# A change to a kernel

A Trainium2 kernel in raw Bass. Each change is traced through the code before it is run; then its result is given, and at the end why.

## The kernel

This version passes the check below. Parts that the changes do not touch are left out, as marked.

~~~python
from contextlib import ExitStack
import numpy as np
import concourse.bass as bass
from concourse import mybir
F32 = mybir.dt.float32
BF16 = mybir.dt.bfloat16
F32R = mybir.dt.float32r
I32 = mybir.dt.int32
U32 = mybir.dt.uint32
U8 = mybir.dt.uint8
ALU = mybir.AluOpType
ACT = mybir.ActivationFunctionType
AX = mybir.AxisListType
P = 128
B, S, D = 16, 256, 256
NCTX, DC = 120, 192
LANES = S // P
TILES = B * LANES
DK = D // P
# ... lines 20 to 31 left out
        self.sem, self.base = sem, 0
    def count(self, n):
        return self.base + n + 1
class Chain:
    def __init__(self, eng, sem):
        self.eng, self.sem, self.n = eng, sem, 0
# ... lines 38 to 44 left out
    def link(self, instruction):
        self.n += 1
        instruction.then_inc(self.sem, 1)
        self.eng.wait_ge(self.sem, self.n)
# ... lines 49 to 52 left out
        held, held_for_one = ctx.enter_context(ExitStack()), ctx.enter_context(ExitStack())
        held_long = ctx.enter_context(ExitStack())
        for lifetime, stage in stages:
# ... lines 56 to 70 left out
class Whole:
    def __init__(self, nc, io, out, ctx):
        self.nc, self.io, self.out = nc, io, out
        self.x_res = ctx.enter_context(nc.sbuf_tensor("x_res", [P, TILES + 1, D], F32))
        self.ident = ctx.enter_context(nc.sbuf_tensor("ident", [P, P], F32))
# ... lines 76 to 84 left out
        self.held = {}
        self.ctx = ctx
        self.chains = {e: ctx.enter_context(nc.semaphore(f"{e}_chain")) for e in ("dve", "pool", "act")}
    def counter(self, name):
        if name not in self.counters:
            self.counters[name] = Counter(self.ctx.enter_context(self.nc.semaphore(name)))
        return self.counters[name]
    def lane(self, s):
        return self.psum[:, 4 * s:4 * s + 4, :]
# ... lines 94 to 103 left out
        w.counter(name).base = HEAD_START
# ... lines 105 to 111 left out
            sp.dma_start(w.ident[:, :], w.io["ident"]).then_inc(first_loaded.sem, 16)
# ... lines 113 to 122 left out
def layernorm_rstd(pool, w, chain, u, s):
    pool.wait_ge(w.counter("stats_ready").sem, w.counter("stats_ready").count(u))
    chain.link(pool.tensor_tensor(w.rstd[:, s:s + 1], w.mean_var[:, s, 1:2], w.eps[:, 0:1], ALU.add))
    pool.tensor_tensor(w.rstd[:, s:s + 1], w.rstd[:, s:s + 1], w.neg_half[:, 0:1],
                       ALU.pow).then_inc(w.counter("rstd_ready").sem, 1)
# ... lines 128 to 133 left out
        last = pe.transpose(bank[:, k * P:(k + 1) * P], xn[:, k * P:(k + 1) * P], ident)
# ... lines 135 to 137 left out
STATE_AT = {name: n for n, name in enumerate(STATE_PARTS)}
HALF_D = D // 2
SPARE = 4 * B * NCTX
def place_states(nc, w, ctx):
    w.held["states"] = ctx.enter_context(nc.sbuf_tensor("ssm_states", [P, len(STATE_PARTS), HALF_D], F32))
def place_powers(nc, w, ctx):
    w.held["powers"] = ctx.enter_context(nc.sbuf_tensor("powers", [P, DK, TILES * P], F32))
    w.held["spare"] = ctx.enter_context(nc.sbuf_tensor("spare", [P, SPARE], F32))
def state(w, name, upto=None):
    first = STATE_AT[name]
# ... lines 148 to 151 left out
    states, io = w.held["states"], w.io
    dt_loaded, loaded = w.counter("dt_loaded"), w.counter("states_loaded")
# ... lines 154 to 157 left out
    for part in ("a_re", "a_im", "c_re", "c_im"):
# ... lines 159 to 174 left out
    link = chain.link
    loaded, dt_ready = w.counter("states_loaded"), w.counter("dt_ready")
# ... lines 177 to 184 left out
    turn = state(w, "sin")
# ... lines 186 to 195 left out
    link = chain.link
# ... lines 197 to 206 left out
    link = chain.link
# ... lines 208 to 244 left out
def power_table(w, far):
    first = TILES * P // 2 if far else 0
# ... lines 247 to 249 left out
    link = chain.link
# ... lines 251 to 280 left out
def attention_and_int8_stage(nc, w, ctx):
# ... lines 282 to 287 left out
    io = w.io
    def sb(name, shape, dt=F32):
        return ctx.enter_context(nc.sbuf_tensor(f"{tag}_{name}", shape, dt))
# ... lines 291 to 299 left out
    is_low = sb("is_low", [2, 1])
    ones_r = sb("ones_r", [P, P], F32R)
# ... lines 302 to 332 left out
    sig = w.counter
# ... lines 334 to 336 left out
        sig(n) for n in ("ctx_copied", "k_psum", "k_ready", "v_psum", "v_ready"))
# ... lines 338 to 340 left out
    normalised, rows_split = sig("normalised"), sig("rows_split")
# ... lines 342 to 364 left out
    with nc.allow_non_contiguous_dma(reason="rows of a weight for each part"), nc.Block() as block:
# ... lines 366 to 419 left out
        def _(dve):
# ... lines 421 to 423 left out
            def prepare_weight8():
# ... lines 425 to 436 left out
                dve.engine_nop().then_inc(w8_quantised.sem, 1)
# ... lines 438 to 441 left out
            def split_bias_row():
# ... lines 443 to 449 left out
                dve.engine_nop().then_inc(rows_split.sem, 1)
            def turn(t, s, batch, exists):
# ... lines 452 to 463 left out
                if exists(3):
                    dve.wait_ge(scores_psum.sem, scores_psum.count(t + 3))
                    chain.link(dve.tensor_reduce(top[:, :, :], scores, AX.X, ALU.max))
                    dve.tensor_tensor(prob[:, p, :, :, :], scores,
                                      top[:, :, :].unsqueeze(3).to_broadcast(all_keys),
                                      ALU.subtract).then_inc(shifted.sem, 1)
# ... lines 470 to 483 left out
                if exists(3):
# ... lines 485 to 487 left out
                    dve.tensor_tensor(prob[:, p, :, :, :], prob[:, p, :, :, :],
                                      total[:, :, :].unsqueeze(3).to_broadcast(all_keys),
                                      ALU.mult).then_inc(normalised.sem, 1)
                if exists(5):
                    layernorm_apply(dve, w, xn[:, p, :], t + 5, p).then_inc(xn_ready.sem, 1)
                if exists(2):
# ... lines 494 to 496 left out
                    dve.engine_nop().then_inc(x_updated.sem, 1)
# ... lines 498 to 514 left out
        def _(act):
# ... lines 516 to 518 left out
            def turn(t, s, batch, exists):
# ... lines 520 to 552 left out
                if s == 0 and exists(4):
                    act.wait_ge(k_psum.sem, k_psum.count(batch + 2))
# ... lines 555 to 557 left out
                if s == 1 and exists(3):
                    act.wait_ge(v_psum.sem, v_psum.count(batch + 2))
# ... lines 560 to 564 left out
        def _(pe):
# ... lines 566 to 576 left out
            def turn(t, s, batch, exists):
                if exists(3):
                    if s == 1:
                        pe.wait_ge(k_ready.sem, k_ready.count(batch + 2))
# ... lines 581 to 589 left out
                if exists(2):
                    pe.wait_ge(normalised.sem, normalised.count(t + 2))
# ... lines 592 to 598 left out
                if exists(4):
                    pe.wait_ge(xn_ready.sem, xn_ready.count(t + 4))
                    transpose_tile(pe, w, xn[:, s, :], w.psum[:, xn_t_bank, :],
                                   w.ident[:, :]).then_inc(xn_t_psum.sem, 1)
                if exists(0):
                    pe.wait_ge(scaled_ready.sem, scaled_ready.count(t))
                if s == 0 and exists(4):
                    pe.wait_ge(ctx_copied.sem, ctx_copied.count(batch + 2))
# ... lines 607 to 617 left out
                if exists(2):
                    if s == 0:
                        pe.wait_ge(v_ready.sem, v_ready.count(batch + 1))
# ... lines 621 to 667 left out
    rest_loaded.base = 64
# ... lines 669 to 674 left out
def narrow_heads_stage(tag, q_w, k_w, v_w, o_w, o_b, q_b, k_b, v_b):
# ... lines 676 to 680 left out
    pair = rows // dim
    cols = parts * pair
    scale = float(dim) ** -0.5
    def place(nc, w, ctx):
        def sb(name, shape, dt=F32):
            return ctx.enter_context(nc.sbuf_tensor(f"{tag}_{name}", shape, dt))
# ... lines 687 to 694 left out
        w.held[tag] = (wq, wk, wv, wo, rows_2, ctx_t, bq, bk, 16 * 9)
    def issue(sp, w):
        io = w.io
        wq, wk, wv, wo, rows_2, ctx_t, bq, bk, _ = w.held[tag]
        loaded = w.counter(f"{tag}_weights_loaded")
# ... lines 700 to 703 left out
        sp.dma_start(rows_2[:, 0, :], io[o_b].partition_broadcast(2)).then_inc(loaded.sem, 16)
        sp.dma_start(rows_2[:, 1, :], io[v_b].partition_broadcast(2)).then_inc(loaded.sem, 16)
# ... lines 706 to 709 left out
    def stage(nc, w, ctx):
        def sb(name, shape, dt=F32):
            return ctx.enter_context(nc.sbuf_tensor(f"{tag}_{name}", shape, dt))
        wq, wk, wv, wo, rows_2, ctx_t, bq, bk, all_loaded = w.held[tag]
        loaded = w.counter(f"{tag}_weights_loaded")
        rows_high = sb("rows_high", [2, 2, D], F32R)
        row_parts = sb("row_parts", [P, 2, D], F32R)
        is_low = sb("is_low", [2, 1])
        ones_r = sb("ones_r", [P, P], F32R)
# ... lines 719 to 732 left out
        prob = sb("prob", [P, LANES, parts, groups, pair, NCTX])
# ... lines 734 to 736 left out
        sig = w.counter
# ... lines 738 to 747 left out
        out_psum, x_updated = sig("out_psum"), sig("x_updated")
        scores = w.psum[:, 0:groups, 0:cols * NCTX].rearrange("p r (k j) -> p r k j", j=NCTX)
        prob_t_banks = (4, 5, 6, 4)
        q_cols = w.psum[:, 4, 0:inner]
# ... lines 752 to 762 stand in the diff
            for t in range(TILES - 4, TILES):
                turn(t, t % LANES, t // LANES, some(t))
        with nc.Block() as block:
            @block.sync
# ... lines 767 to 769 left out
            def _(pool):
# ... lines 771 to 773 left out
                def turn(t, s, batch, exists):
                    if s == 0:
                        chain.restart_always()
                    if s == 1 and exists(3):
                        if exists(1):
                            pool.wait_ge(v_psum.sem, v_psum.count(batch + 1))
# ... lines 780 to 785 stand in the diff
            def _(dve):
                chain = Chain(dve, w.chains["dve"])
                dve.wait_ge(loaded.sem, all_loaded)
                dve.tensor_scalar(is_low[:, :], w.ident[0:2, 1:2], -1.0, None, ALU.mult)
                dve.memset(row_parts[:, :, :].bitcast(F32), 0.0)
                dve.memset(top[:, :, :], 0.0)
                dve.tensor_copy(ones_r[:, :], w.ones[:, :])
                chain.link(dve.tensor_copy(rows_high[:, :, :], rows_2[:, :, :]))
                dve.scalar_tensor_tensor(row_parts[0:2, :, :], rows_high[:, :, :].bitcast(F32), is_low[:, :],
                                         rows_2[:, :, :], ALU.mult, ALU.add)
                dve.tensor_reduce(mask[:, :], w.ident[:, :].rearrange("p (r a e) -> p a r e", a=pair, e=dim),
                                  AX.XY, ALU.max)
                chain.link(dve.tensor_reduce(is_col[:, :], w.ident[:, :].rearrange("p (r k) -> p k r", k=rows)
                                             [:, 0:cols, :], AX.X, ALU.max))
                dve.tensor_tensor(bk_masked[:, :, :], bk[:, :].unsqueeze(2).to_broadcast([P, parts, pair]),
                                  mask[:, :].unsqueeze(1).to_broadcast([P, parts, pair]), ALU.mult)
# ... lines 802 to 804 left out
                dve.engine_nop().then_inc(tables_ready.sem, 1)
                def turn(t, s, batch, exists):
# ... lines 807 to 831 left out
                turns(dve, turn)
                chain.restart_always()
            @block.scalar
            def _(act):
                act.wait_ge(tables_ready.sem, tables_ready.count(0))
                act.wait_ge(v_cleared.sem, v_cleared.count(0))
                def keep_prob_t(u, r):
# ... lines 839 to 844 stand in the diff
                            keep_prob_t(t + 1, r)
                    if exists(2):
                        act.wait_ge(top_t_psum.sem, top_t_psum.count(t + 2))
                        act.activation(top_t[:, :], top_t_cols, ACT.Copy).then_inc(top_t_ready.sem, 1)
# ... lines 849 to 859 left out
                    if s == 1 and exists(3):
                        act.wait_ge(k_psum.sem, k_psum.count(batch + 2))
                        for m in range(parts):
                            for a in range(pair):
                                last = act.activation(k_t[:, m, a, :], kv_cols[:, m * NCTX:(m + 1) * NCTX],
# ... lines 865 to 870 stand in the diff
                            last = act.activation(q_t[:, m, :], q_cols[:, m * P:(m + 1) * P], ACT.Identity,
                                                  bias=bq[:, m:m + 1])
                        last.then_inc(q_ready.sem, 1)
# ... lines 874 to 877 left out
                    if s == 0 and exists(2):
                        act.wait_ge(v_psum.sem, v_psum.count(batch + 1))
                        for a in range(pair):
                            last = act.activation(
                                v[:, a, :].rearrange("j (g a e) -> j g a e", a=pair, e=dim)[:, :, a, :],
# ... lines 883 to 889 stand in the diff
                pe.wait_ge(tables_ready.sem, tables_ready.count(0))
                def turn(t, s, batch, exists):
                    if exists(2):
                        if s == 0:
                            pe.wait_ge(k_ready.sem, k_ready.count(batch + 1))
# ... lines 895 to 897 left out
                        for m in range(parts):
                            for r in range(groups):
                                here = slice(r * rows, (r + 1) * rows)
                                last = pe.matmul(w.psum[:, r, m * pair * NCTX:(m + 1) * pair * NCTX],
                                                 q_t[here, m, :], k_t[here, m, :, :], start=True, stop=True)
                        last.then_inc(scores_psum.sem, 1)
                    if exists(1):
                        pe.wait_ge(exped.sem, exped.count(t + 1))
                        if s == 1:
                            pe.wait_ge(v_ready.sem, v_ready.count(batch + 1))
# ... lines 908 to 916 left out
                    if s == 1 and exists(3):
                        pe.wait_ge(ctx_copied.sem, ctx_copied.count(batch + 2))
# ... lines 919 to 933 left out
                    if exists(2):
# ... lines 935 to 937 left out
                        pe.transpose(top_t_cols, top[:, :, :], w.ident[:, :]).then_inc(top_t_psum.sem, 1)
                    if exists(3):
                        pe.wait_ge(xn_ready.sem, xn_ready.count(t + 3))
                        transpose_tile(pe, w, xn[:, 1 - s, :], xn_t_cols, w.ident[:, :]).then_inc(xn_t_psum.sem, 1)
# ... lines 942 to 970 left out
                    if exists(1):
                        pe.wait_ge(prob_t_ready.sem, prob_t_ready.count((t + 1) * groups + 3))
                        for m in range(parts):
                            for a in range(pair):
                                for r in range(groups):
                                    here = slice(r * rows, (r + 1) * rows)
                                    first = m * P + r * rows
                                    last = pe.matmul(attn_cols[here, m * P:(m + 1) * P], v[:, a, first:first + rows],
                                                     prob_t[:, r, m * pair + a, :], start=(a == 0),
                                                     stop=(a == pair - 1))
                        pe.wait_ge(share_ready.sem, share_ready.count(t + 1))
                        for m in range(parts):
                            last = pe.transpose(share_cols[:, m * P:(m + 1) * P],
                                                share[:, m * heads // parts:(m + 1) * heads // parts, :], w.ident[:, :])
                        last.then_inc(share_psum.sem, 1)
                turns(pe, turn)
# ... lines 987 to 992 left out
    return place, issue, stage
EXPERTS = 16
PAIRS = EXPERTS // 2
CUTS = 4
# ... lines 997 to 1002 stand in the diff
        for k in range(DK):
# ... lines 1004 to 1023 stand in the diff
    xn_low = sb("xn_low", [P, LANES, DK, P], F32R)
    top = sb("top", [P, LANES])
    e = sb("e", [P, LANES, EXPERTS])
    total = sb("total", [P, LANES])
    best = sb("best", [P, LANES, 8])
    best_at = sb("best_at", [P, LANES, 8], U32)
    at = sb("at", [P, LANES, 2])
    pick = sb("pick", [P, LANES, 2, EXPERTS])
    weight = sb("weight", [P, LANES, EXPERTS])
# ... lines 1033 to 1042 stand in the diff
    gate_psum, shifted, exped = sig("scores_psum"), sig("shifted"), sig("exped")
    weights_ready = sig("inverse_ready")
    expert_psum, gated_ready, gated_used = sig("expert_psum"), sig("gated_ready"), sig("gated_used")
    STATS_AT, NORM_AT, TURN_AT, GATE_AT, SHIFT_AT, EXP_AT, PICK_AT = 0, 0, 2, 3, 3, 4, 4
# ... lines 1047 to 1067 stand in the diff
                    prepare(i * LANES + s + 1, 1 - s)
            chain.restart_always()
# ... lines 1070 to 1076 stand in the diff
                chain.link(dve.tensor_reduce(top[:, s:s + 1], logits, AX.X, ALU.max))
                dve.tensor_scalar(e[:, s, :], logits, top[:, s:s + 1], None, ALU.subtract
                                  ).then_inc(shifted.sem, 1)
            def pick_two(u, s):
# ... lines 1081 to 1086 left out
                for n in range(2):
                    chain.link(dve.tensor_scalar(pick[:, s, n, :], iota[:, :], at[:, s, n:n + 1],
# ... lines 1089 to 1092 left out
            def add_pair(u, s, p):
                n = u * PAIRS + p
                if p > 0:
                    dve.wait_ge(gated_used.sem, gated_used.count(n - 1))
                dve.wait_ge(gated_ready.sem, gated_ready.count(n))
                slot = (s * PAIRS + p) % RING
                chain.link(dve.tensor_tensor(w.x_res[:, u, :], w.x_res[:, u, :], gated[:, slot, 0, :], ALU.add))
# ... lines 1100 to 1120 stand in the diff
                for s in range(LANES):
                    u = i * LANES + s
                    for p in range(PAIRS):
                        add_pair(u, s, p)
# ... lines 1125 to 1134 left out
        def _(act):
            def turned(u, s):
                act.wait_ge(xn_t_psum.sem, xn_t_psum.count(u))
                turned_xn = w.lane(s)[:, 0, 0:D].rearrange("p (k t) -> p k t", t=P)
                act.activation(xn_t[:, s, :, :], turned_xn, ACT.Copy)
                act.activation(xn_high[:, s, :, :], turned_xn, ACT.Copy).then_inc(xn_t_ready.sem, 1)
# ... lines 1141 to 1143 left out
            def gate_pair(u, s, p):
                n = u * PAIRS + p
                local = s * PAIRS + p
                act.wait_ge(expert_psum.sem, expert_psum.count(n))
                back = RING if local >= RING else local % RING + 1
                act.wait_ge(gated_used.sem, gated_used.count(n - back))
                for h in range(2):
                    x = 2 * p + h
                    last = act.activation(gated[:, local % RING, h, :],
                                          w.lane(s)[:, 1 + p % 3, h * D:(h + 1) * D], ACT.Relu,
# ... lines 1154 to 1163 stand in the diff
                    u = i * LANES + s
                    act.wait_ge(weights_ready.sem, weights_ready.count(u))
                    for p in range(PAIRS):
                        gate_pair(u, s, p)
                        if p == TURN_AT:
# ... lines 1169 to 1172 left out
        def _(pe):
            def normalised(u, s):
                pe.wait_ge(xn_ready.sem, xn_ready.count(u))
                transpose_tile(pe, w, xn[:, s, :], w.lane(s)[:, 0, :], w.ident[:, :]).then_inc(xn_t_psum.sem, 1)
            def logits(u, s):
                pe.wait_ge(xn_t_ready.sem, xn_t_ready.count(u))
                for k in range(DK):
# ... lines 1180 to 1217 stand in the diff
    chunk = 4 * NCTX
    chunks = B // 4
    KEYS = B * NCTX
    KT = KEYS // P
# ... lines 1222 to 1228 left out
    io = w.io
    def sb(name, shape, dt=F32):
        return ctx.enter_context(nc.sbuf_tensor(f"global_{name}", shape, dt))
# ... lines 1232 to 1251 left out
    sig = w.counter
    loaded, bout_loaded = sig("weights_loaded"), sig("bout_loaded")
# ... lines 1254 to 1258 left out
    scores_psum, bias_ready, exped = sig("scores_psum"), sig("shifted"), sig("exped")
    prob_t_psum, high_ready, low_ready = sig("prob_t_psum"), sig("prob_t_high_ready"), sig("prob_t_low_ready")
# ... lines 1261 to 1274 left out
    def looked_back(eng, event, n):
        if n >= 0:
            eng.wait_ge(event.sem, event.count(n))
    with nc.Block() as block:
        @block.sync
        def _(sp):
# ... lines 1281 to 1287 left out
            sp.dma_start(bout[:, :], io["L2_xattn_bout"].partition_broadcast(P)).then_inc(bout_loaded.sem, 16)
# ... lines 1289 to 1303 left out
        def _(dve):
# ... lines 1305 to 1317 left out
            for i in range(B):
                if i + 2 < B:
                    measure(i + 2)
                if i in KEYS_BEHIND:
# ... lines 1322 to 1324 left out
                    dve.tensor_tensor(k_low[:, keys], w.psum[:, c, 0:chunk], k_high[:, keys].bitcast(F32),
                                      ALU.subtract).then_inc(k_ready.sem, 1)
                if i == QUERIES_BEHIND:
                    looked_back(dve, q_high_ready, 0)
                    dve.tensor_tensor(q_low[:, 0, :], w.psum[:, 7, :], q_high[:, 0, :].bitcast(F32),
                                      ALU.subtract).then_inc(q_ready.sem, 1)
# ... lines 1331 to 1357 left out
        def _(pe):
            for i in range(B):
# ... lines 1360 to 1367 left out
                if i in KEYS_BEHIND:
                    c = KEYS_BEHIND[i]
                    if c == 0:
                        pe.wait_ge(loaded.sem, loaded.base + 16)
                        pe.wait_ge(kv_loaded.sem, kv_loaded.base + 32)
# ... lines 1373 to 1376 left out
                if i == QUERIES_BEHIND:
                    pe.wait_ge(wq_loaded.sem, wq_loaded.base + 16)
# ... lines 1379 to 1389 left out
    with nc.Block() as block:
        @block.sync
        def _(sp):
            for h in range(heads):
                part = slice(h * dim, (h + 1) * dim)
# ... lines 1395 to 1403 left out
                sp.dma_start(wo[:, :], io["L2_xattn_Wout"][part, :]).then_inc(wo_loaded.sem, 16)
# ... lines 1405 to 1424 left out
        def _(dve):
            chain = Chain(dve, w.chains["dve"])
            def low(dst, psum, high, high_is_ready, n, ready):
                dve.wait_ge(high_is_ready.sem, high_is_ready.count(n))
                dve.tensor_tensor(dst, psum, high.bitcast(F32), ALU.subtract).then_inc(ready.sem, 1)
            def maximum(n, j):
# ... lines 1431 to 1435 left out
                dve.tensor_scalar(bias[:, j % 2:j % 2 + 1], bias[:, j % 2:j % 2 + 1], -scale, None,
                                  ALU.mult).then_inc(bias_ready.sem, 1)
# ... lines 1438 to 1449 left out
            def sums(n, t):
                dve.wait_ge(exped.sem, exped.count((n * QT + QT) * chunks - 1))
                chain.link(dve.tensor_reduce(inverse[:, t % 2, :], part_sum[:, t % 2, :, :], AX.X, ALU.add))
                chain.link(dve.reciprocal(inverse[:, t % 2, :], inverse[:, t % 2, :]))
# ... lines 1454 to 1461 left out
            def head(h, first, last):
                chain.restart_always()
                for t in range(QUADS):
                    n = h * QUADS + t
                    before, after = not (first and t == 0), not (last and t == LAST)
                    turns_head = t == LAST and after
                    for j in range(QT):
                        if turns_head and j == 0:
                            for c in range(chunks):
# ... lines 1471 to 1480 stand in the diff
                            if k == 2 and before:
                                if first and t == 1:
                                    dve.wait_ge(bias_added.sem, bias_added.count(0))
# ... lines 1484 to 1503 left out
        def _(act):
# ... lines 1505 to 1518 left out
            def exponential(n, par, j, c):
                if c == 0:
                    act.wait_ge(bias_ready.sem, bias_ready.count(n * QT + j))
# ... lines 1522 to 1561 left out
        def _(pe):
            pe.wait_ge(loaded.sem, loaded.base + 16)
# ... lines 1564 to 1568 left out
            def keys(h, c, free):
                if c == 0:
                    pe.wait_ge(kv_loaded.sem, kv_loaded.base + 32 * h + 32)
# ... lines 1572 to 1588 left out
            def scores(n, par, j, new_keys=None, fresh=False):
# ... lines 1590 to 1592 left out
                for c in range(chunks):
# ... lines 1594 to 1597 left out
                    part = slice(c * chunk, (c + 1) * chunk)
                    three_passes(w.psum[:, c, 0:chunk], (q_high[:, par, tokens], q_low[:, par, tokens]),
                                 (k_high[:, part], k_low[:, part])).then_inc(scores_psum.sem, 1)
# ... lines 1601 to 1615 left out
            def head(h, first, last):
                for t in range(QUADS):
# ... lines 1618 to 1620 left out
                    for j in range(QT):
# ... lines 1622 to 1636 left out
                        if j == 2 and not (last and t >= LAST - 1):
# ... lines 1638 to 1643 left out
                            if t == LAST - 1:
                                pe.wait_ge(wq_loaded.sem, wq_loaded.base + 16 * h + 32)
                            queries(n + 2, (t + 2) % QUADS)
                        for k in shares[j]:
                            if t == 0 and k % 4 == 0:
                                pe.wait_ge(v_ready.sem, v_ready.count(h * QT + k // 4))
                            pe.wait_ge(low_ready.sem, low_ready.count(n * KT + k))
# ... lines 1651 to 1672 left out
                    if t == 0:
                        pe.wait_ge(wo_loaded.sem, wo_loaded.base + 16 * h + 16)
# ... lines 1675 to 1695 left out
SPARE_AT = {"transform": (0, 2560), "weight": (2560, 3072), "bias": (3072, 3328), "tables": (3328, 7424)}
def spare(w, name):
    first, end = SPARE_AT[name]
    return w.held["spare"][:, first:end]
def issue_ternary(sp, w):
    loaded, transform_loaded = w.counter("ternary_loaded"), w.counter("transform_loaded")
    sp.dma_start(spare(w, "weight").bitcast(I32).rearrange("p (k n) -> p k n", k=DK),
                 w.io["ternary_t"].rearrange("(k p) n -> p k n", p=P)).then_inc(loaded.sem, 16)
    sp.dma_start(spare(w, "bias"), w.io["L2_ffn_bias"].partition_broadcast(P)).then_inc(loaded.sem, 16)
    sp.dma_start(spare(w, "transform")[0:B_PARTS * SEQ_A].rearrange("p (b n) -> p b n", b=B_STEPS),
                 w.io["lag_transform"]).then_inc(transform_loaded.sem, 16)
def ternary_and_spectrum_stage(nc, w, ctx):
    io = w.io
    def sb(name, shape, dt=F32):
        return ctx.enter_context(nc.sbuf_tensor(f"ternary_{name}", shape, dt))
# ... lines 1711 to 1727 left out
    sig = w.counter
    scale_loaded, loaded, transform_loaded = sig("act_scale_loaded"), sig("ternary_loaded"), sig("transform_loaded")
# ... lines 1730 to 1741 left out
    with nc.allow_non_contiguous_dma(reason="biases by partition"), nc.Block() as block:
        @block.sync
        def _(sp):
            sp.dma_start(act_scale[:, :], io["act_scale"].partition_broadcast(P)).then_inc(scale_loaded.sem, 16)
# ... lines 1746 to 1852 left out
        def _(pe):
# ... lines 1854 to 1871 left out
            for t in range(FIRST, B):
# ... lines 1873 to 1882 left out
                if 0 <= t + 2 < B:
# ... lines 1884 to 1887 left out
                    bank = w.psum[:, turned_bank[p], 0:D].bitcast(BF16)
# ... lines 1889 to 1913 left out
def place_selective(nc, w, ctx):
    def keep(name, shape, dt=F32):
        return ctx.enter_context(nc.sbuf_tensor(f"sel_{name}", shape, dt))
# ... lines 1917 to 1928 left out
    held, io = w.held["selective"], w.io
    loaded, late = w.counter("selective_loaded"), w.counter("late_weights_loaded")
# ... lines 1931 to 1937 left out
    sp.dma_start(held["gate"][:, :], io["mod_gate"].partition_broadcast(P)).then_inc(loaded.sem, 16)
# ... lines 1939 to 1948 left out
def selective_stage(nc, w, ctx):
# ... lines 1950 to 1953 left out
    held = w.held["selective"]
    wq, wk, wv, bias_rows, rows = (held[n] for n in ("wq", "wk", "wv", "bias_rows", "rows"))
    gate, w1, b1, w2, forward, backward = (held[n] for n in ("gate", "w1", "b1", "w2", "forward", "backward"))
    text_u8, vision_u8, ctx_t, g_ffn, b_ffn = (held[n] for n in ("text_u8", "vision_u8", "ctx_t", "g_ffn", "b_ffn"))
    def sb(name, shape, dt=F32):
        return ctx.enter_context(nc.sbuf_tensor(f"sel_{name}", shape, dt))
    powers = w.held["powers"]
    room = [[powers[:, k, :], 0] for k in range(2)] + [[w.held["spare"][:, :], 0]]
    def reused(n, shape):
        size = int(np.prod(shape[1:]))
        whole, first = room[n]
# ... lines 1965 to 1971 left out
    is_low = sb("is_low", [2, 1])
    ones_r = sb("ones_r", [P, P], F32R)
# ... lines 1974 to 2007 left out
    sig = w.counter
    loaded, late_loaded = sig("selective_loaded"), sig("late_weights_loaded")
# ... lines 2010 to 2033 left out
        _, mean_var, r, offset = norms[half]
# ... lines 2035 to 2040 left out
        _, mean_var, r, _ = norms["a"]
# ... lines 2042 to 2048 left out
    with nc.Block() as block:
# ... lines 2050 to 2335 left out
        def _(pe):
# ... lines 2337 to 2369 left out
            def iteration(M, T, F, now, done):
# ... lines 2371 to 2426 left out
                if T:
                    i, p = T
                    need(pe, "q_ready", i)
                    for odd in range(2):
                        if odd:
                            need(pe, "scores_half", i)
                        for s in range(LANES):
                            for hd in (odd, 2 + odd):
                                part = slice(hd * dim, (hd + 1) * dim)
# ... lines 2436 to 2496 left out
    film_loaded.base = all_film_loaded
def chosen_attention_stage(nc, w, ctx):
    experts, slots, hp, rotate = 8, 32, 128, 64
# ... lines 2500 to 2502 left out
    io = w.io
    N = B * slots
    def sb(name, shape, dt=F32):
        return ctx.enter_context(nc.sbuf_tensor(f"cho_{name}", shape, dt))
# ... lines 2507 to 2516 left out
    iota = sb("iota", [P, slots])
# ... lines 2518 to 2541 left out
    sig = w.counter
# ... lines 2543 to 2560 left out
    with nc.Block() as block:
# ... lines 2562 to 2566 left out
            sp.dma_start(iota[:, :], io["iota"][1:1 + slots].partition_broadcast(P)).then_inc(of_tables.sem, 16)
# ... lines 2568 to 2602 left out
        def _(dve):
# ... lines 2604 to 2615 left out
            def choose():
# ... lines 2617 to 2619 left out
                dve.engine_nop().then_inc(sig(stepped).sem, 1)
# ... lines 2621 to 2625 left out
                dve.engine_nop().then_inc(sig(stepped).sem, 1)
                need(dve, turned, 1)
                link(dve.tensor_copy(chosen_t[:, :, :], w.psum[:, 1, 0:S].rearrange("p (l x) -> p l x", l=LANES)))
                dve.engine_nop().then_inc(sig(stepped).sem, 1)
# ... lines 2630 to 2641 left out
            def turn_heads(e):
                base = 3 * (e % 2)
# ... lines 2644 to 2652 left out
                dve.engine_nop().then_inc(sig("qkv_kept").sem, 1)
            def shift_scores(i):
# ... lines 2655 to 2659 left out
                dve.tensor_tensor(masked[:, :, :], masked[:, :, :], top[:, :].unsqueeze(2).to_broadcast(in_group),
                                  ALU.subtract).then_inc(sig("shifted").sem, 1)
            def weight_hot(i):
                need(dve, "hot_t_psum", i - 1)
                link(one_hot(i, hot))
                dve.tensor_tensor(hot, hot, score_t[:, :, of_batch(i)].unsqueeze(3).to_broadcast(places),
                                  ALU.mult).then_inc(sig("gated_ready").sem, 1)
            def normalise(i):
                need(dve, "exped", i)
                link(dve.reciprocal(total[:, :], total[:, :]))
                dve.tensor_tensor(masked[:, :, :], masked[:, :, :], total[:, :].unsqueeze(2).to_broadcast([P, GROUPS, P]),
                                  ALU.mult).then_inc(sig("normalised").sem, 1)
# ... lines 2672 to 2676 left out
            for i in range(B):
                measure(i)
                if i == 0:
                    link(dve.memset(wr_wide[:, :, :], 0.0))
                    dve.wait_ge(of_gate.sem, 16)
                    dve.tensor_copy(wr_wide[:, :, P - experts:P], wr[:, :, :]).then_inc(sig("tables_ready").sem, 1)
            dve.wait_ge(of_tables.sem, of_tables.base + 16 * 5)
# ... lines 2684 to 2709 left out
        def _(act):
# ... lines 2711 to 2745 left out
            for e in range(experts):
                base = 3 * (e % 2)
# ... lines 2748 to 2773 left out
        def _(pe):
            def gate(i):
                need(pe, "xn_t_ready", i)
                first = P - experts - i * experts
# ... lines 2778 to 2817 left out
            pe.wait_ge(of_tables.sem, of_tables.base + 16 * 5)
# ... lines 2819 to 2833 left out
            pe.wait_ge(of_weights.sem, of_weights.base + 16 * 3)
# ... lines 2835 to 2837 left out
            for e in range(experts):
                base = 3 * (e % 2)
# ... lines 2840 to 2849 left out
            for i in range(B):
# ... lines 2851 to 2874 left out
                for g, _ in groups:
                    for x in range(HALF):
                        rows = slice(x * slots, (x + 1) * slots)
# ... lines 2878 to 2882 left out
    w.advance(**{name: experts for name in per_expert})
    w.advance(**{name: 1 for name in single})
    w.advance(half_swapped=2 * experts, choice_step=3, choice_turned=3)
place_narrow_heads, issue_narrow_heads, narrow_heads = narrow_heads_stage(
    "self1", "L1_xattn_w_q", "L1_xattn_w_k", "L1_xattn_w_v", "L1_xattn_w_o", "L1_xattn_b_o", "L1_xattn_b_q",
    "L1_xattn_b_k", "L1_xattn_b_v")
# ... lines 2889 to 2897 stand in the diff
    ("hold long", place_selective),
    ("compute", ternary_and_spectrum_stage),
    ("last of long", selective_stage),
    ("compute", chosen_attention_stage),
]
def shape_tables():
    turn = 2.0 * np.pi / FREQ
# ... lines 2905 to 2908 left out
    last = np.cos(np.pi * t)
# ... lines 2910 to 2953 left out
    for part in ("A_re", "A_im", "C_re", "C_im"):
# ... lines 2955 to 2963 left out
    arrays, io = {}, {}
    for name, a in lay_out(inputs).items():
        arrays[f"in_{name}"] = a
        io[name] = nc.dram_tensor(f"in_{name}", a.shape, mybir.dt.from_np(a.dtype), kind="ExternalInput").ap()
# ... lines 2968 to 2971 left out
~~~

## The check

Each version is built for the chip and then run in the instruction-level simulator with its race detector on. The run must end, and the outputs must be finite and agree with the reference within bounds. A version can fail by a data race, a semaphore race, a deadlock, NaN or inf, wrong values, a read of memory that it has not written, or a refusal by the build. The simulator fills memory that was never written with NaN and refuses most reads of bytes that still belong to an earlier tile. The race detector takes semaphore waits and drains, with what follows from them, as order. Queue order serves between TensorE's matmuls and transposes, except in the row-tile case below; on another engine it does not order a compute instruction's write after an earlier compute instruction's read, whatever the distance. It also counts as data races, when nothing orders them, two engines on one PSUM bank and 32-partition quadrant, reads included; two matmuls from different row tiles of one tiling mode into one bank and quadrant; and two Pool instructions in which different Q7 cores both read or both write the same 16 partitions, the cores being counted from each operand's start partition. A wait on an engine's compute instruction covers its earlier compute instructions. Most reads of SBUF or PSUM bytes last written under another tensor's name are refused, padding included.

## Change 1, to the kernel above

~~~diff
--- before.py
+++ after.py
@@ -752,11 +752,13 @@
         xn_t_cols, kv_cols = w.psum[:, 5, 0:D], w.psum[:, 5, D:2 * D]
         top_t_cols, out_cols = w.psum[:, 6, 0:P], w.psum[:, 6, D:2 * D]
         attn_cols, share_cols = w.psum[:, 7, 0:inner], w.psum[:, 7, inner:2 * inner]
-        def turns(eng, turn):
+        def turns(eng, turn, between=None):
             def some(t):
                 return lambda ahead: 0 <= t + ahead < TILES
             for t in range(-4, 0):
                 turn(t, t % LANES, t // LANES, some(t))
+            if between is not None:
+                between()
             with eng.Fori(0, B - 2) as i:
                 for s in range(LANES):
                     turn(i * LANES + s, s, i, lambda ahead: True)
@@ -780,6 +782,8 @@
                         pool.tensor_copy(ctx_b[:, :, :], ctx_t[:, :, batch + 2, :]).then_inc(ctx_copied.sem, 1)
                     if exists(4):
                         layernorm_rstd(pool, w, chain, t + 4, s)
+                    if s == 0 and exists(0):
+                        low_of_expert(pool, w, batch)
                 turns(pool, turn)
                 chain.restart_always()
             @block.vector
@@ -839,6 +843,9 @@
                     act.wait_ge(prob_t_psum.sem, prob_t_psum.count(u * groups + r))
                     act.activation(prob_t[:, r, :, :], w.psum[0:NCTX, prob_t_banks[r], 0:cols * P]
                                    .rearrange("p (k t) -> p k t", t=P), ACT.Copy).then_inc(prob_t_ready.sem, 1)
+                def weights_of_experts():
+                    for c in range(CUTS):
+                        act.wait_ge(w.counter(f"cut{c}_loaded").sem, 16 * DK)
                 def turn(t, s, batch, exists):
                     if exists(1):
                         for r in range(3):
@@ -865,6 +872,8 @@
                                                       ACT.Identity, bias=bk_masked[:, m, a:a + 1],
                                                       scale=mask[:, a:a + 1])
                         last.then_inc(k_ready.sem, 1)
+                    if s == 0 and exists(0):
+                        high_of_expert(act, w, batch)
                     if exists(3):
                         act.wait_ge(q_psum.sem, q_psum.count(t + 3))
                         for m in range(parts):
@@ -883,7 +892,7 @@
                                 kv_cols[0:NCTX, :].rearrange("j (g a e) -> j g a e", a=pair, e=dim)[:, :, a, :],
                                 ACT.Copy)
                         last.then_inc(v_ready.sem, 1)
-                turns(act, turn)
+                turns(act, turn, weights_of_experts)
             @block.tensor
             def _(pe):
                 pe.wait_ge(loaded.sem, all_loaded)
@@ -997,6 +1006,11 @@
 EC = EXPERTS // CUTS
 def place_experts(nc, w, ctx):
     w.held["experts"] = ctx.enter_context(nc.sbuf_tensor("moe_we", [P, DK, EXPERTS, D], F32))
+def place_expert_parts(nc, w, ctx):
+    def sb(name, shape, dt=F32):
+        return ctx.enter_context(nc.sbuf_tensor(f"moe_{name}", shape, dt))
+    w.held["expert_parts"] = (sb("we_high", [P, DK, EXPERTS, D], F32R), sb("we_low", [P, DK, EXPERTS, D], F32R))
+    w.held["expert_gate"] = (sb("gate", [P, DK, EXPERTS]), sb("iota", [P, EXPERTS]))
 def issue_experts(sp, w):
     we = w.held["experts"]
     for c in range(CUTS):
@@ -1004,20 +1018,30 @@
             sp.dma_start(we[:, k, c * EC:(c + 1) * EC, :],
                          w.io["expert_t"][k * P:(k + 1) * P, c * EC:(c + 1) * EC, :]
                          ).then_inc(w.counter(f"cut{c}_loaded").sem, 16)
+    gate, iota = w.held["expert_gate"]
+    gate_loaded = w.counter("expert_gate_loaded")
+    sp.dma_start(gate[:, :, :], w.io["gate_t"].rearrange("(k p) e -> p k e", p=P)).then_inc(gate_loaded.sem, 16)
+    sp.dma_start(iota[:, :], w.io["iota"][0:EXPERTS].partition_broadcast(P)).then_inc(gate_loaded.sem, 16)
+def high_of_expert(act, w, e):
+    we, (we_high, _) = w.held["experts"], w.held["expert_parts"]
+    act.activation(we_high[:, :, e, :], we[:, :, e, :], ACT.Copy).then_inc(w.counter("we_high_ready").sem, 1)
+def low_of_expert(pool, w, e):
+    we, (we_high, we_low) = w.held["experts"], w.held["expert_parts"]
+    high_ready = w.counter("we_high_ready")
+    pool.wait_ge(high_ready.sem, high_ready.count(e))
+    pool.tensor_tensor(we_low[:, :, e, :], we[:, :, e, :], we_high[:, :, e, :].bitcast(F32), ALU.subtract
+                       ).then_inc(w.counter("we_low_ready").sem, 1)
 def experts_stage(nc, w, ctx):
     io = w.io
     def sb(name, shape, dt=F32):
         return ctx.enter_context(nc.sbuf_tensor(f"moe_{name}", shape, dt))
-    gate = sb("gate", [P, DK, EXPERTS])
-    we = w.held["experts"]
-    we_high = sb("we_high", [P, DK, EXPERTS, D], F32R)
-    we_low = sb("we_low", [P, DK, EXPERTS, D], F32R)
-    be = sb("be", [2, EXPERTS, D])
-    be_high = sb("be_high", [2, EXPERTS, D], F32R)
+    gate, iota = w.held["expert_gate"]
+    we_high, we_low = w.held["expert_parts"]
+    be = sb("be", [2, 2, EC, D])
+    be_high = sb("be_high", [2, EC, D], F32R)
     be_parts = sb("be_parts", [P, EXPERTS, D], F32R)
     ones_r = sb("ones_r", [P, P], F32R)
     is_low = sb("is_low", [2, 1])
-    iota = sb("iota", [P, EXPERTS])
     xn = sb("xn", [P, LANES, D])
     xn_t = sb("xn_t", [P, LANES, DK, P])
     xn_high = sb("xn_high", [P, LANES, DK, P], F32R)
@@ -1033,10 +1057,9 @@
     RING = 3
     gated = sb("gated", [P, RING, 2, D])
     sig = w.counter
-    loaded = sig("weights_loaded")
-    few_loaded = loaded.base + 16 * 4
     cut_loaded = [sig(f"cut{c}_loaded") for c in range(CUTS)]
-    high_ready, low_ready = sig("we_high_ready"), sig("we_low_ready")
+    rows_loaded = 16 * (DK + 2)
+    gate_loaded, low_ready = sig("expert_gate_loaded"), sig("we_low_ready")
     bias_ready, bias_cleared = sig("expert_bias_ready"), sig("expert_bias_cleared")
     xn_ready, xn_t_psum, xn_t_ready = sig("xn_ready"), sig("xn_t_psum"), sig("xn_t_ready")
     parts_ready = sig("xn_parts_ready")
@@ -1047,21 +1070,29 @@
     with nc.Block() as block:
         @block.sync
         def _(sp):
-            sp.dma_start(gate[:, :, :], io["gate_t"].rearrange("(k p) e -> p k e", p=P)).then_inc(loaded.sem, 16)
-            sp.dma_start(iota[:, :], io["iota"][0:EXPERTS].partition_broadcast(P)).then_inc(loaded.sem, 16)
-            for row in range(2):
-                sp.dma_start(be[row:row + 1, :, :], io["L1_ffn_expert_b"].rearrange("(a e) n -> a e n", a=1)
-                             ).then_inc(loaded.sem, 16)
+            for c in range(CUTS):
+                if c >= 2:
+                    sp.wait_ge(bias_ready.sem, bias_ready.count(c - 2))
+                for row in range(2):
+                    sp.dma_start(be[row:row + 1, c % 2, :, :], io["L1_ffn_expert_b"][c * EC:(c + 1) * EC, :]
+                                 .rearrange("(a e) n -> a e n", a=1)).then_inc(cut_loaded[c].sem, 16)
         @block.gpsimd
         def _(pool):
             chain = Chain(pool, w.chains["pool"])
-            def prepare(u, s):
-                layernorm_rstd(pool, w, chain, u, s)
+            def low_part(u, s):
                 pool.wait_ge(xn_t_ready.sem, xn_t_ready.count(u))
                 pool.tensor_tensor(xn_low[:, s, :, :], xn_t[:, s, :, :], xn_high[:, s, :, :].bitcast(F32),
                                    ALU.subtract).then_inc(parts_ready.sem, 1)
-            pool.memset(be_parts[:, :, :].bitcast(F32), 0.0).then_inc(bias_cleared.sem, 1)
-            prepare(0, 0)
+            def prepare(u, s):
+                layernorm_rstd(pool, w, chain, u, s)
+                low_part(u, s)
+            def clear_rows(c):
+                pool.memset(be_parts[:, c * EC:(c + 1) * EC, :].bitcast(F32), 0.0).then_inc(bias_cleared.sem, 1)
+            layernorm_rstd(pool, w, chain, 0, 0)
+            clear_rows(0)
+            low_part(0, 0)
+            for c in range(1, CUTS):
+                clear_rows(c)
             with pool.Fori(0, B) as i:
                 chain.restart_always()
                 for s in range(LANES):
@@ -1070,7 +1101,6 @@
         @block.vector
         def _(dve):
             chain = Chain(dve, w.chains["dve"])
-            dve.wait_ge(loaded.sem, few_loaded)
             def shift(u, s):
                 logits = w.lane(s)[:, 0, 0:EXPERTS]
                 dve.wait_ge(gate_psum.sem, gate_psum.count(u))
@@ -1100,21 +1130,24 @@
                 dve.tensor_tensor(w.x_res[:, u, :], w.x_res[:, u, :], gated[:, slot, 1, :],
                                   ALU.add).then_inc(gated_used.sem, 1)
             layernorm_stats(dve, w, chain, 0, 0)
-            dve.tensor_scalar(is_low[:, :], w.ident[0:2, 1:2], -1.0, None, ALU.mult)
+            def split_rows(c):
+                part = slice(c * EC, (c + 1) * EC)
+                dve.wait_ge(cut_loaded[c].sem, rows_loaded)
+                chain.link(dve.tensor_copy(be_high[:, :, :], be[:, c % 2, :, :]))
+                dve.wait_ge(bias_cleared.sem, bias_cleared.count(c))
+                chain.link(dve.scalar_tensor_tensor(be_parts[0:2, part, :], be_high[:, :, :].bitcast(F32),
+                                                    is_low[:, :], be[:, c % 2, :, :], ALU.mult, ALU.add))
+                dve.engine_nop().then_inc(bias_ready.sem, 1)
+            chain.link(dve.tensor_scalar(is_low[:, :], w.ident[0:2, 1:2], -1.0, None, ALU.mult))
             dve.tensor_copy(ones_r[:, :], w.ones[:, :])
-            chain.link(dve.tensor_copy(be_high[:, :, :], be[:, :, :]))
-            dve.wait_ge(bias_cleared.sem, bias_cleared.count(0))
-            chain.link(dve.scalar_tensor_tensor(be_parts[0:2, :, :], be_high[:, :, :].bitcast(F32), is_low[:, :],
-                                                be[:, :, :], ALU.mult, ALU.add))
-            dve.engine_nop().then_inc(bias_ready.sem, 1)
             layernorm_apply(dve, w, xn[:, 0, :], 0, 0).then_inc(xn_ready.sem, 1)
+            split_rows(0)
             shift(0, 0)
-            for c in range(CUTS):
-                dve.wait_ge(high_ready.sem, high_ready.count(c))
-                part = (slice(None), slice(None), slice(c * EC, (c + 1) * EC), slice(None))
-                dve.tensor_tensor(we_low[part], we[part], we_high[part].bitcast(F32), ALU.subtract
-                                  ).then_inc(low_ready.sem, 1)
+            split_rows(1)
+            dve.wait_ge(gate_loaded.sem, 16 * 2)
             pick_two(0, 0)
+            for c in range(2, CUTS):
+                split_rows(c)
             chain.restart_always()
             with dve.Fori(0, B) as i:
                 chain.restart_always()
@@ -1154,10 +1187,6 @@
                                           scale=weight[:, s, x:x + 1])
                 last.then_inc(gated_ready.sem, 1)
             turned(0, 0)
-            for c in range(CUTS):
-                act.wait_ge(cut_loaded[c].sem, 16 * DK)
-                part = (slice(None), slice(None), slice(c * EC, (c + 1) * EC), slice(None))
-                act.activation(we_high[part], we[part], ACT.Copy).then_inc(high_ready.sem, 1)
             exponential(0, 0)
             with act.Fori(0, B) as i:
                 for s in range(LANES):
@@ -1180,38 +1209,40 @@
                     last = pe.matmul(w.lane(s)[:, 0, 0:EXPERTS], xn_t[:, s, k, :], gate[:, k, :],
                                      start=(k == 0), stop=(k == DK - 1))
                 last.then_inc(gate_psum.sem, 1)
+            def tile(u, s, first=False):
+                pe.wait_ge(parts_ready.sem, parts_ready.count(u))
+                for p in range(PAIRS):
+                    bank = w.lane(s)[:, 1 + p % 3, :]
+                    if p >= 3:
+                        pe.wait_ge(gated_ready.sem, gated_ready.count(u * PAIRS + p - 3))
+                    if first and p % 2 == 0:
+                        pe.wait_ge(bias_ready.sem, bias_ready.count(p // 2))
+                    pe.matmul(bank, ones_r[:, :], be_parts[:, 2 * p:2 * p + 2, :], start=True, stop=False)
+                    for k in range(DK):
+                        pair = (slice(None), k, slice(2 * p, 2 * p + 2), slice(None))
+                        pe.matmul(bank, xn_low[:, s, k, :], we_high[pair], start=False, stop=False)
+                        pe.matmul(bank, xn_high[:, s, k, :], we_low[pair], start=False, stop=False)
+                        last = pe.matmul(bank, xn_high[:, s, k, :], we_high[pair], start=False,
+                                         stop=(k == DK - 1))
+                    last.then_inc(expert_psum.sem, 1)
+                    if p == TURN_AT:
+                        normalised(u + 1, 1 - s)
+                    if p == GATE_AT:
+                        logits(u + 1, 1 - s)
             normalised(0, 0)
-            pe.wait_ge(loaded.sem, few_loaded)
+            pe.wait_ge(gate_loaded.sem, 16 * 2)
             logits(0, 0)
-            pe.wait_ge(bias_ready.sem, bias_ready.count(0))
-            pe.wait_ge(high_ready.sem, high_ready.count(CUTS - 1))
-            pe.wait_ge(low_ready.sem, low_ready.count(CUTS - 1))
-            with pe.Fori(0, B) as i:
+            pe.wait_ge(low_ready.sem, low_ready.count(EXPERTS - 1))
+            for s in range(LANES):
+                tile(s, s, first=(s == 0))
+            with pe.Fori(1, B) as i:
                 for s in range(LANES):
-                    u = i * LANES + s
-                    pe.wait_ge(parts_ready.sem, parts_ready.count(u))
-                    for p in range(PAIRS):
-                        bank = w.lane(s)[:, 1 + p % 3, :]
-                        if p >= 3:
-                            pe.wait_ge(gated_ready.sem, gated_ready.count(u * PAIRS + p - 3))
-                        pe.matmul(bank, ones_r[:, :], be_parts[:, 2 * p:2 * p + 2, :], start=True, stop=False)
-                        for k in range(DK):
-                            pair = (slice(None), k, slice(2 * p, 2 * p + 2), slice(None))
-                            pe.matmul(bank, xn_low[:, s, k, :], we_high[pair], start=False, stop=False)
-                            pe.matmul(bank, xn_high[:, s, k, :], we_low[pair], start=False, stop=False)
-                            last = pe.matmul(bank, xn_high[:, s, k, :], we_high[pair], start=False,
-                                             stop=(k == DK - 1))
-                        last.then_inc(expert_psum.sem, 1)
-                        if p == TURN_AT:
-                            normalised(u + 1, 1 - s)
-                        if p == GATE_AT:
-                            logits(u + 1, 1 - s)
-    loaded.base = few_loaded
+                    tile(i * LANES + s, s)
     w.advance(**{name: TILES + 1 for name in (
         "stats_ready", "rstd_ready", "xn_ready", "xn_t_psum", "xn_t_ready", "xn_parts_ready", "scores_psum",
         "shifted", "exped", "inverse_ready")})
     w.advance(expert_psum=TILES * PAIRS, gated_ready=TILES * PAIRS, gated_used=TILES * PAIRS,
-              we_high_ready=CUTS, we_low_ready=CUTS, expert_bias_ready=1, expert_bias_cleared=1)
+              we_high_ready=EXPERTS, we_low_ready=EXPERTS, expert_bias_ready=CUTS, expert_bias_cleared=CUTS)
 def global_attention_stage(nc, w, ctx):
     heads, dim = 8, 128
     scale = 1.5 * float(dim) ** -0.5
@@ -1471,10 +1502,10 @@
                                 low_keys(h + 1, c)
                         elif after:
                             maximum(n + 1, j)
+                        if j == 0:
+                            sums(n, t)
                         if j == 1 and before:
                             output(n - 1, (t - 1) % QUADS, 1)
-                        if j == 2:
-                            sums(n, t)
                         if j == 2 and not (last and t >= LAST - 1):
                             low_queries(n + 2, t % 2)
                         for k in turned_in[j]:
@@ -2889,9 +2920,10 @@
 STAGES = [
     ("hold long", place_states),
     ("hold", place_experts),
-    ("hold for one stage", place_narrow_heads),
+    ("hold", place_narrow_heads),
     ("compute", attention_and_int8_stage),
-    ("last of one stage", narrow_heads),
+    ("hold", place_expert_parts),
+    ("compute", narrow_heads),
     ("last of all", experts_stage),
     ("hold long", place_powers),
     ("compute", global_attention_stage),
~~~

### Trace

1. The hunks in order.
- `turns` gains `between`, called after the four prologue turns.
- Pool's turn in the narrow-heads stage gains `low_of_expert(pool, w, batch)`.
- ACT gains `weights_of_experts` (waits on `cut0..3_loaded`) and `high_of_expert(act, w, batch)`; its `turns` call passes the hook.
- `place_expert_parts` holds `we_high`, `we_low`, gate and iota; `issue_experts` loads gate and iota on `expert_gate_loaded`.
- The experts stage shrinks `be` to two slots and `be_high` to one, and waits on changed counters.
- SP loads bias rows by cut; Pool clears `be_parts` by cut; DVE splits it by cut; ACT and DVE lose their weight splitting.
- PE peels the first batch as `tile(s, s, first=...)`, then runs `Fori(1, B)`. The advances change.
- The global stage moves `sums(n, t)` from j=2 to j=0.
- STAGES changes lifetimes: narrow-heads weights become "hold".

2. Is every expert split exactly once? Prologue t=-4..-1 gives `exists(0)` false. `Fori(0, 14)` handles batches 0..13 at s=0. The tail t=28 gives batch 14 and t=30 gives batch 15; t=29 and t=31 have s=1. That is 16 experts and 16 increments each of `we_high_ready` and `we_low_ready`, matching `advance(...=EXPERTS)`. PE waits `low_ready.count(EXPERTS - 1)`, which is base+16.

3. Is `we` present before use? `between` makes ACT wait for each cut at `16 * DK` = 32: two DMAs per cut, k=0 and k=1. Pool waits `high_ready.count(e)`, given by ACT after those waits, so Pool's read of `we` and of `we_high` is ordered. Both operands start at partition 0 in SBUF and the output `we_low` is disjoint from Pool's other writes. No PSUM operand is given to Pool. All 128 partitions of every expert are written under the new names.

4. Can Pool's new wait close a cycle? At a turn t with s=0, Pool first does `layernorm_rstd` for t+4, where it exists, then waits for ACT's high part of the same batch. ACT at s=0 first waits for `prob_t_psum` of t+1 and `top_t_psum` of t+2. The printed PE waits behind those name work of the same or earlier turns; `ctx_copied` is waited at s=1 and copied at Pool's s=1. Nothing printed at s=0 needs Pool's following turn. The remaining Pool lines are left out, but the printed ones give no cycle.

5. Are the placement and the issue in step? `issue_experts` reads `w.held["expert_gate"]`, placed after the attention stage. Its call is left out. The printed ACT hook waits for cuts inside narrow heads, and no printed line calls the issue before placement, so no KeyError follows from the print.

6. Space. Experts stage: `be` falls from 16384 to 8192 bytes per partition, `be_high` from 16384 to 4096, a gain of 20480. The narrow-heads holdings now stay: `ctx_t`, four weights, rows, `bq` and `bk`, whose shapes are left out. In narrow heads 65536 bytes of parts plus 192 are added. Known large items are `x_res` 33792, `we` 32768 and parts 65536, 132096 together against about 212992. The total cannot be formed; this remains a risk. LIFO order holds, since all three holds go to the held stack and leave at "last of all".

7. Bias rows. SP for c=0,1 fills slots 0,1; c=2 waits `bias_ready.count(0)`, c=3 waits `count(1)`. Each cut's semaphore goes 32 to 64, and `rows_loaded` = 16*(2+2) = 64, the full total. The earlier wait at 32 was met in the previous block, before these DMAs are issued. The source `[4, 256]` rearranged to `[1, 4, 256]` matches `be[row:row+1, c % 2, :, :]`. The Trainium skill's page on DMA says only the full count means landed; both rows are included.

8. `split_rows(c)`: the copy to `be_high` is linked, the `scalar_tensor_tensor` is linked, then the nop signals. So rewriting `be_high` at c+1 follows its last reader, and SP's refill of slot c%2 follows both readers. `is_low` is now linked before use as a pointer scalar, the hazard the Trainium skill's VectorE page measures as stale. `be_parts` rows 2..127 come from Pool's clear of the same cut, waited by `bias_cleared.count(c)`.

9. Startup order. Pool: rstd(0), clear 0, low_part(0), clears 1..3. DVE: stats(0), apply(0), split 0 (needs clear 0, which needs no apply), shift(0), split 1 (needs clear 1, behind `xn_t_ready` 0, reached through apply, PE and ACT), pick_two, splits 2 and 3. PE: gate wait, logits(0), `tile(0,0,first)`. Pair p reads experts 2p, 2p+1 in cut p//2; waits at p=0,2,4,6 name 0,1,2,3. At p=3 PE needs `gated_ready` 0, which needs only pick_two and bank 1. `xn_ready` 1, needed at p=2, comes from the DVE loop after splits 2 and 3, which depend on SP and Pool alone. No cycle.

10. Removed waits. DVE's `few_loaded` wait covered iota, gate and `be`: iota is now behind `gate_loaded` at 32 before `pick_two`, `be` behind the cut waits. PE waits 32 before `logits(0, 0)`. `ones_r` is copied before split 0's linked operations, so `bias_ready` covers it. `weights_loaded` has no DMAs here and its base is no longer raised, so the global stage's `loaded.base + 16` keeps agreeing.

11. PE loop: peeled u=0,1, then i=1..15 gives u=2..31; `normalised(u + 1)` reaches 32, matching `TILES + 1`.

12. Does `sums` at j=0 deadlock or overwrite? It waits for exponentials of n through the last j. Their biases were given by `maximum(n, 3)` one block earlier. In an ordinary block `maximum(n+1, 0)` comes first, and scores reuse banks 0..3 for every j, so those exponentials must be draining already. At the head turn, `low_keys` reads the same banks' keys. In the last block nothing new is needed from DVE.

13. `inverse[:, t % 2]` is then rewritten earlier. `output(n-1, ..., 1)` at j=1 concerns the other parity. The block n-2 reader ran at n-1, j=1, and `maximum` and `bias` work at j=2,3 lies between. Their links are left out in part, but `sums(n)` also waits for exponentials whose `bias_ready` comes from DVE after that reader, which orders the write. `part_sum` of this parity is written next for n+2, after later DVE biases.

14. Weighing: no fault is found. Space is the main unseen risk. The riskiest new access is PE's reading of `be_parts` while DVE and Pool still fill later cuts; `pe.wait_ge(bias_ready.sem, bias_ready.count(p // 2))` closes it. The forecast is a pass.

Verdict before the run: it passes the check (chance of passing: 80 in 100).

### Result

The version passed the check. It also gave the right result on a Trainium2 chip.

## Why change 1 passed

A near version failed with a semaphore race:

~~~text
SemaphoreRace: DVE (I-2626) waits for semaphore $173 weights_loaded >= 32, which can be met by SP (I-2566) (incremented it to 16), SP (I-2567) (incremented it to 32) and also by SP (I-2568) (incremented it to 48), SP (I-2569) (incremented it to 64): on hardware the wait may pass after either.
~~~

From that version to this one:

~~~diff
--- before.py
+++ after.py
@@ -1058,6 +1058,6 @@
     gated = sb("gated", [P, RING, 2, D])
     sig = w.counter
-    loaded = sig("weights_loaded")
-    rows_loaded = [loaded.base + 16 * 2 * (c + 1) for c in range(CUTS)]
+    cut_loaded = [sig(f"cut{c}_loaded") for c in range(CUTS)]
+    rows_loaded = 16 * (DK + 2)
     gate_loaded, low_ready = sig("expert_gate_loaded"), sig("we_low_ready")
     bias_ready, bias_cleared = sig("expert_bias_ready"), sig("expert_bias_cleared")
@@ -1076,5 +1076,5 @@
                 for row in range(2):
                     sp.dma_start(be[row:row + 1, c % 2, :, :], io["L1_ffn_expert_b"][c * EC:(c + 1) * EC, :]
-                                 .rearrange("(a e) n -> a e n", a=1)).then_inc(loaded.sem, 16)
+                                 .rearrange("(a e) n -> a e n", a=1)).then_inc(cut_loaded[c].sem, 16)
         @block.gpsimd
         def _(pool):
@@ -1133,5 +1133,5 @@
             def split_rows(c):
                 part = slice(c * EC, (c + 1) * EC)
-                dve.wait_ge(loaded.sem, rows_loaded[c])
+                dve.wait_ge(cut_loaded[c].sem, rows_loaded)
                 chain.link(dve.tensor_copy(be_high[:, :, :], be[:, c % 2, :, :]))
                 dve.wait_ge(bias_cleared.sem, bias_cleared.count(c))
@@ -1239,5 +1239,4 @@
                 for s in range(LANES):
                     tile(i * LANES + s, s)
-    loaded.base = rows_loaded[CUTS - 1]
     w.advance(**{name: TILES + 1 for name in (
         "stats_ready", "rstd_ready", "xn_ready", "xn_t_psum", "xn_t_ready", "xn_parts_ready", "scores_psum",
~~~

The easiest place to break is the split by cut of the bias-row loads. SP issues the rows of cuts 0 and 1 with no wait between them, because only `if c >= 2:` waits. Four DMAs can therefore be in flight while DVE needs only the first two.

The near version counted all rows on `weights_loaded`, and `split_rows(0)` waited for 32. Its message names that wait: SP I-2566 and I-2567 bring the semaphore to 32, but I-2568 and I-2569, which by the code are likely the rows of cut 1, can also meet it. The Trainium skill's DMA page gives the rule: when DMAs in flight share a semaphore, a wait for only the earlier ones' share of the count can pass too soon, since a later one's early engine increments can fill it.

This version uses `.then_inc(cut_loaded[c].sem, 16)` and `dve.wait_ge(cut_loaded[c].sem, rows_loaded)`. Each cut receives two weight loads (32) and two row loads (32). `rows_loaded = 16 * (DK + 2)` is 64, the full total, so the increments of another cut cannot meet it. ACT's wait at `16 * DK` = 32 stands in the narrow-heads block, before SP adds the row increments in the next block. SP's wait on `bias_ready.count(c - 2)` separately protects the two `be` slots.

The trace in hindsight. Step 7 decided it: separate semaphores, the full total of 64, and the earlier wait at 32 met before the row DMAs.

Step 9 is false where it says splits 2 and 3 "depend on SP and Pool alone". SP's refills wait for DVE's `bias_ready` 0 and 1, and Pool's clears stand behind `low_part(0, 0)`, which needs ACT's `xn_t_ready`. Those are earlier events, so no cycle follows.

Step 12 guesses with `maximum(n, 3)`, since the value of `QT` is not printed, and with "must be draining already". Steps 4, 5 and 13 rest partly on left-out lines. The pass settles the space doubt of step 6 and, for the checker, the doubts about placement, deadlock and the moved `sums`.

To carry over. When one load is cut into several whose DMAs can be in flight together, check for each wait that every later load that adds to its semaphore is ordered after the wait or after the increments that the wait counts. If a semaphore is reused from an earlier stage, check also that the new increments are ordered after the earlier wait or after the increments it counted, and that the new threshold counts every increment that is ordered after neither the new wait nor the increments it counts.
